# A change to a kernel

A Trainium2 kernel in raw Bass. Each change is traced through the code before it is run; then its result is given, and at the end why.

## The inputs

The reference program's inputs, by name, type and shape:

~~~text
L0_attn_x: float32 [2, 1024, 128]
L0_attn_W_qkv: float32 [128, 384]
L0_attn_b_qkv: float32 [384]
L0_attn_W_proj: float32 [128, 128]
L0_attn_b_proj: float32 [128]
L0_ffn_gate_w: float32 [128, 16]
L0_ffn_gate_b: float32 [16]
L0_ffn_shared_wg: float32 [128, 64]
L0_ffn_shared_wu: float32 [128, 64]
L0_ffn_shared_wd: float32 [64, 128]
L0_ffn_experts_wg: float32 [16, 128, 64]
L0_ffn_experts_wu: float32 [16, 128, 64]
L0_ffn_experts_wd: float32 [16, 64, 128]
~~~

## The kernel

This version passes the check below. Parts that the changes do not touch are left out, as marked.

~~~python
from contextlib import ExitStack
import concourse.bass as bass
import numpy as np
from concourse import mybir
F32 = mybir.dt.float32
F32R = mybir.dt.float32r
BF16 = mybir.dt.bfloat16
ALU = mybir.AluOpType
ACT = mybir.ActivationFunctionType
AX_X = mybir.AxisListType.X
P = 128
B, T, C = 2, 1024, 128
H = 16
DH = C // H
NT = B * T // P
TB = T // P
E = 16
I = 64
NCH = E // 2
SLAB = 512
NS = B * T // SLAB
TPS = SLAB // P
EPS = 1e-5
GH = 4
NG = B * H // GH
SPLIT = ((0, 0), (0, 1), (0, 2), (1, 0), (1, 1), (2, 0))
# ... lines 27 to 36 left out
def bf16_parts(a):
    parts, rest = [], np.asarray(a, np.float64)
    for _ in range(3):
        p = rest.astype(mybir.dt.np(BF16))
        parts.append(p)
        rest = rest - p.astype(np.float64)
    return parts
def constants():
# ... lines 45 to 53 left out
    for h in range(H):
        for p, part in enumerate(bf16_parts(sl[h] * coef)):
            q[p * TB:(p + 1) * TB, h] = part
        for p, part in enumerate(bf16_parts(-sl[h] * coef * away)):
# ... lines 58 to 65 left out
    sel = np.zeros((3, E, NCH, 2, I), bf)
    for e in range(E):
        sel[:, e, e // 2, e % 2, :] = 0.25
    return {
        "identity": np.eye(P, dtype=np.float32),
        "identity_bf": np.eye(P).astype(bf),
        "select": sel.reshape(3 * E, NCH * P),
# ... lines 73 to 80 left out
def allocate(nc, ctx):
    m = Mem()
    def sb(name, cols, dt=F32, rows=P):
        return ctx.enter_context(nc.sbuf_tensor(name, [rows, cols], dt))
    m.x = sb("x", NT * C)[:, :].rearrange("p (n c) -> p n c", n=NT)
    m.q = sb("q_rows", H * T, BF16)
# ... lines 87 to 93 stand in the diff
    m.vcur = sb("v_group", TB * GH * VW)
    m.ident = sb("identity_s", P)
    m.ident_bf = sb("identity_bf_s", P, BF16)
    m.gate_b = sb("gate_b_s", E)
    m.w_proj = sb("w_proj_s", C)
    m.b_proj = sb("b_proj_s", C)
    m.b_qk = sb("b_qk_s", 2)
    m.stats = sb("stats", NT * 6)
    m.mv = sb("mean_var", NT * 2)
    m.rs = sb("rstd", NT * 4)
# ... lines 104 to 109 left out
    m.recip = sb("recip", TB * GH)
    m.bias_loaded = ctx.enter_context(nc.semaphore("bias_loaded"))
    m.rows_0 = ctx.enter_context(nc.semaphore("rows_of_group_0"))
    m.rows = ctx.enter_context(nc.semaphore("rows_of_later_groups"))
    m.decay_loaded = [ctx.enter_context(nc.semaphore(f"decay_loaded_{h}")) for h in range(2)]
# ... lines 115 to 130 stand in the diff
        dve.tensor_scalar(var_eps, mv[:, :, 1], EPS, None, ALU.add).then_inc(var_ready, 1)
        dve.wait_ge(sd_ready, 1)
        link(dve.reciprocal(r, sd))
        link(dve.tensor_tensor(t, r, r, ALU.mult))
# ... lines 135 to 149 stand in the diff
        for s in range(NS):
# ... lines 151 to 164 stand in the diff
    def __call__(self, ins):
        self.done += 1
        ins.then_inc(self.sem, 1)
# ... lines 168 to 175 stand in the diff
        def sb(what, cols, dt=F32):
            return ctx.enter_context(nc.sbuf_tensor(f"{name}_{what}_s", [P, cols], dt))[:, :]
        x_n = sb("x_n", NT * C).rearrange("p (n c) -> p n c", n=NT)
        xT = [sb(f"xT_{k}", NT * P, F32R) for k in ("high", "low")]
        wT = sb("wT", NT * P, BF16)
        sig = sb("sigmoid", NT * 24).rearrange("p (n e) -> p n e", n=NT)
        rep = sb("replaced", NT * 24).rearrange("p (n e) -> p n e", n=NT)
        top = sb("top", NT * 8).rearrange("p (n e) -> p n e", n=NT)
        two = sb("two", NT * 8).rearrange("p (n e) -> p n e", n=NT)
        sums = sb("sums", NT)
        inv = sb("inv", NT)
        wts = sb("wts", NT * E).rearrange("p (n e) -> p n e", n=NT)
        parts = sb("parts", NT * 3 * E, BF16).rearrange("p (n k e) -> p n k e", n=NT, k=3)
        hid = [sb(f"hid{k}", SLAB) for k in range(3)]
        hid_parts = [[sb(f"hid_{k}{c}", SLAB, F32R) for c in range(NCH + 1)] for k in ("high", "low")]
        th = [m.v[:, s * SLAB:(s + 1) * SLAB] for s in range(3)]
        silu = [sb(f"silu{k}", SLAB) for k in range(3)]
        gated = m.vcur[:, 0:SLAB]
        out_sb = m.y[:, 0:SLAB]
        raw_sh, raw_sd, raw_route = m.y[:, 0:2 * I], m.y[:, P:P + C], m.y[:, 2 * P:2 * P + E]
        raws = [(m.v[:, :], m.w_gu, 0, 2 * NCH * P), (raw_sh, m.w_gu, 2 * NCH * P, P),
                (m.vcur[:, :], m.w_dn, 0, NCH * C)]
        ps = m.ps
# ... lines 199 to 213 stand in the diff
        hid_s = sem("hidden")
        hidh_s, hidl_s = sem("hidden_high"), sem("hidden_low")
        down_s = sem("down")
        sum_s = sem("sum")
# ... lines 218 to 232 stand in the diff
                    sp.dma_start(m.ident_bf[:, :], d["identity_bf"]).then_inc(const_s, 16)
                    gate_up = m.v[:, :].rearrange("p (w e i) -> p w e i", w=2, e=E)
                    for w, key in enumerate(("experts_wg", "experts_wu")):
                        sp.dma_start(gate_up[:, w], d[key].rearrange("e d i -> d e i")).then_inc(weights_s, 16)
                    sp.dma_start(raw_sh[:, 0:I], d["shared_wg"]).then_inc(weights_s, 16)
                    sp.dma_start(raw_sh[:, I:2 * I], d["shared_wu"]).then_inc(weights_s, 16)
                    sp.dma_start(m.vcur[:, :].rearrange("p (c k) -> p c k", c=NCH),
                                 d["experts_wd"].rearrange("(c e) i d -> (e i) c d", e=2)).then_inc(weights_s, 16)
                    sp.dma_start(raw_sd[0:I], d["shared_wd"]).then_inc(weights_s, 16)
                    sp.dma_start(m.select[0:3 * E, :], d["select"]).then_inc(weights_s, 16)
                    sp.dma_start(m.q[ROWS_D:ROWS_1, :], d["q_bias"]).then_inc(m.bias_loaded, 16)
                    sp.dma_start(m.k[ROWS_D:ROWS_2, :].rearrange("p (h t) -> p h t", h=H),
                                 d["k_bias"].unsqueeze(1).to_broadcast([ROWS_B + 3, H, T])
                                 ).then_inc(m.bias_loaded, 16)
                if x_out is not None:
                    for s in range(NS):
                        sp.wait_ge(x_s, s + 1)
                        sp.dma_start(x_out[:, s * TPS:(s + 1) * TPS],
                                     m.x[:, s * TPS:(s + 1) * TPS]).then_inc(store_s, 16)
# ... lines 252 to 260 stand in the diff
                        pool.tensor_tensor(part[1][:, at:at + size], raw, part[0][:, at:at + size].bitcast(F32),
                                           ALU.subtract).then_inc(low_s, 1)
                    pool.wait_ge(high_s, len(raws) + 2)
# ... lines 264 to 298 stand in the diff
                    gate = gate_ps[c % 2] if c < NCH else shared_ps[rows]
                    act.activation(th[c % 3][rows], gate, ACT.Tanh, scale=0.5).then_inc(th_s, 1)
                def high(s, c, first):
                    n = s * N + c
                    rows = slice(0, P) if c < NCH else slice(0, I)
                    if not first:
                        act.wait_ge(down_s, n - N + 1)
                    act.wait_ge(hid_s, n + 1)
                    act.activation(hid_parts[0][c][rows], hid[c % 3][rows], ACT.Copy).then_inc(hidh_s, 1)
                def sum_out(s):
                    act.wait_ge(down_s, (s + 1) * N)
                    if not isinstance(s, int) or s > 0:
                        act.wait_ge(turned_s, s)
# ... lines 312 to 317 stand in the diff
                            tanh(s + 1, 0)
                        if c == DOWN_LAG and not first:
# ... lines 320 to 325 stand in the diff
                slab(NS - 1, False, True)
                sum_out(NS - 1)
# ... lines 328 to 362 stand in the diff
                    k = base + s * (2 * NCH + 1) + 2 * c
                    dve.wait_ge(th_s, n + 1)
                    shared = c == NCH
                    rows = slice(0, I) if shared else slice(0, P)
                    gate = shared_ps[rows] if shared else gate_ps[c % 2]
                    dve.scalar_tensor_tensor(silu[c % 3][rows], th[c % 3][rows], 1.0, gate,
                                             ALU.add, ALU.mult).then_inc(link_s, 1)
                    dve.wait_ge(link_s, k + 1)
                    if not isinstance(s, int) or n >= 3:
                        dve.wait_ge(hidl_s, n - 2)
                    if shared:
                        dve.scalar_tensor_tensor(hid[c % 3][rows], silu[c % 3][rows], 0.25, shared_ps[I:2 * I],
                                                 ALU.mult, ALU.mult).then_inc(hid_s, 1)
                        return
                    dve.wait_ge(up_s, s * NCH + c + 1)
                    dve.tensor_tensor(gated, silu[c % 3], up_ps[c % 2], ALU.mult).then_inc(link_s, 1)
# ... lines 379 to 417 stand in the diff
                                        xT[b][:, bass.ts(s, SLAB)], start=(k == 0), stop=(k == 2))
                    return ins
                def products(s, c):
# ... lines 421 to 431 stand in the diff
                        ins = pe.matmul(out_ps, m.w_dn[a][rows, c * C:(c + 1) * C], hid_parts[b][c][rows],
                                        start=(c == 0 and k == 0), stop=(c == NCH and k == 2),
                                        skip_group_check=True)
                    ins.then_inc(down_s, 1)
                def turn(s):
                    pe.wait_ge(sum_s, s + 1)
                    for j in range(TPS):
                        ins = pe.transpose(shared_ps[:, j * P:(j + 1) * P], out_sb[:, j * P:(j + 1) * P],
                                           m.ident[:, :])
                    ins.then_inc(turned_s, 1)
                def slab(s, first, last):
                    for c in range(N):
                        nxt = c + 2
# ... lines 445 to 451 stand in the diff
                            pe.wait_ge(hid_s, s * N + NCH - 1 + nxt - N)
                            products(s + 1, nxt - N)
                        if c >= DOWN_LAG:
                            if c == DOWN_LAG and not first:
                                pe.wait_ge(sum_s, s)
                            down(s, c - DOWN_LAG)
                        elif not first:
# ... lines 459 to 469 stand in the diff
                slab(NS - 1, False, True)
                for c in range(N - DOWN_LAG, N):
                    down(NS - 1, c)
                turn(NS - 1)
ROW_INCS = 16 * 2 * len(RUNS)
def store_q(eng, scratch, parts, b, n, done):
    for k in range(3):
        to = scratch[b, 0, k].rearrange("c t -> (c t)").rearrange(
            "(e g n j t) -> n (e g) j t", e=DH, g=H // GH, n=2, j=GH)[n]
        eng.dma_start(to, parts[:, b, 0, k, n * SLAB:(n + 1) * SLAB]).then_inc(done, 16)
def load_rows(eng, m, scratch, b, g, groups, done):
    size = groups * GH * T
    at = g * GH * T
    for w, rows in enumerate((m.q, m.k)):
        parts = scratch[b, w].rearrange("k (e g) c -> k e (g c)", e=DH)[:, :, at:at + size]
        for lo, hi in RUNS:
            first, step = SPLIT[lo][w], SPLIT[lo + 1][w] - SPLIT[lo][w] if hi - lo > 1 else 1
            assert [x[w] for x in SPLIT[lo:hi]] == [first + step * n for n in range(hi - lo)]
            if step:
                source = parts[first:first + hi - lo]
            else:
                source = parts[first].unsqueeze(0).to_broadcast([hi - lo, DH, size])
            eng.dma_start(rows[lo * DH:hi * DH, at:at + size], source).then_inc(done, 16)
def qkv_phase(nc, m, d, scratch):
    with ExitStack() as ctx:
        def sem(what):
            return ctx.enter_context(nc.semaphore(f"qkv_{what}"))
        def sb(what, cols, dt=F32):
            return ctx.enter_context(nc.sbuf_tensor(f"qkv_{what}_s", [P, cols], dt))[:, :]
        x_n = sb("x_n", NT * C).rearrange("p (n c) -> p n c", n=NT)
        xT = sb("xT", NT * P)
        parts = sb("parts", B * 2 * 3 * T, BF16).rearrange("p (b w k t) -> p b w k t", b=B, w=2, k=3)
# ... lines 502 to 504 left out
        rest = [m.y[:, 0:SLAB], m.y[:, SLAB:2 * SLAB]]
        v = m.v[:, :].rearrange("p (b g t k) -> p b g t k", b=B, g=H // GH, t=TB)
        bank = [m.ps[:, b * 512:(b + 1) * 512] for b in range(8)]
        qk_ps = bank[4:8] + bank[0:4]
        v_ps = bank[4:8]
        link_s = sem("link")
        ln = [link_s, sem("var"), sem("sd"), sem("xn"), sem("xt_psum"), sem("xt"), None]
        xt_ready = ln[5]
        w_s, w_qk_s, qk_s, v_s = sem("weights"), sem("qk_columns"), sem("qk_psum"), sem("v_psum")
        full_s = sem("full")
# ... lines 515 to 521 stand in the diff
            b, at = s * SLAB // T, s * SLAB % T
            return parts[:, b, w, k, at:at + SLAB]
        with nc.Block() as block:
            @block.sync
            def _(sp):
# ... lines 527 to 531 left out
                for b in range(B):
                    for n in range(2):
                        sp.wait_ge(p3_s, 2 * (2 * b + n) + 1)
                        store_q(sp, scratch, parts, b, n, stored[b])
                    sp.wait_ge(p3_s, 4 * (b + 1))
                    sp.dma_start(scratch[b, 1].rearrange("k c t -> c k t"), parts[:, b, 1]).then_inc(stored[b], 16)
# ... lines 538 to 546 left out
            def _(act):
                ln_scalar(act)
                for n, (s, w) in enumerate(order):
                    act.wait_ge(full_s, n + 1)
                    act.activation(part(s, w, 0), rest[n % 2], ACT.Copy).then_inc(p1_s, 1)
                    act.wait_ge(r1_s, n + 1)
                    act.activation(part(s, w, 1), rest[n % 2], ACT.Copy).then_inc(p2_s, 1)
            @block.gpsimd
            def _(pool):
# ... lines 556 to 558 left out
                for n, (s, w) in enumerate(order):
                    pool.wait_ge(p2_s, n + 1)
                    pool.tensor_tensor(part(s, w, 2), rest[n % 2], part(s, w, 1), ALU.subtract).then_inc(p3_s, 1)
            @block.vector
            def _(dve):
                link = Chain(dve, link_s)
                ln_vector(dve, link)
                dve.wait_ge(w_s, w_incs)
                def full(n):
# ... lines 568 to 571 left out
                    dve.tensor_scalar(rest[n % 2], qk_ps[n], m.b_qk[:, w:w + 1], SCALE if w == 0 else 1.0,
                                      ALU.add, ALU.mult).then_inc(full_s, 1)
                full(0)
                for n, (s, w) in enumerate(order):
# ... lines 576 to 578 left out
                    dve.tensor_tensor(rest[n % 2], rest[n % 2], part(s, w, 0), ALU.subtract).then_inc(r1_s, 1)
                for n in range(NT):
                    b, t = divmod(n, TB)
                    if n % TPS == 0:
                        dve.wait_ge(v_s, n // TPS + 1)
                    dve.tensor_tensor(v[:, b, :, t], v_ps[n // TPS][:, n % TPS * P:(n % TPS + 1) * P].rearrange(
                        "p (g k) -> p g k", g=H // GH), b_v.rearrange("p (g k) -> p g k", g=H // GH),
# ... lines 586 to 592 stand in the diff
                for n, (s, w) in enumerate(order):
                    pe.matmul(qk_ps[n], w_qk[:, w * C:(w + 1) * C], xT[:, s * SLAB:(s + 1) * SLAB],
                              start=True, stop=True).then_inc(qk_s, 1)
                for n in range(NT):
                    if n % TPS == 0:
                        pe.wait_ge(full_s, n // TPS + 1)
                    ins = pe.matmul(v_ps[n // TPS][:, n % TPS * P:(n % TPS + 1) * P], xT[:, n * P:(n + 1) * P],
                                    w_qkv[:, 2 * C:3 * C], start=True, stop=True)
                    if n % TPS == TPS - 1:
                        ins.then_inc(v_s, 1)
# ... lines 603 to 605 left out
HALF = TILES // 2
# ... lines 607 to 641 left out
def use(g, what):
    if isinstance(g, int) and g < 1:
        return BEFORE_USES.index(what) if g < 0 else len(BEFORE_USES) + FIRST_USES.index(what)
    order = LAST_USES if isinstance(g, int) and g == NG - 1 else BODY_USES
    return g * len(BODY_USES) + (len(BEFORE_USES) - 1) + order.index(what)
def turn_of(g, what):
    return use(g if isinstance(g, int) else 2, what) % 2
def key_order(i):
    half = TB // 2
# ... lines 651 to 657 left out
def attention_phase(nc, m, d, scratch):
    assert len(BODY_USES) % 2 == 0
    with ExitStack() as ctx:
        def sem(what):
            return ctx.enter_context(nc.semaphore(f"att_{what}"))
        def sb(what, cols, dt=F32):
            return ctx.enter_context(nc.sbuf_tensor(f"att_{what}_s", [P, cols], dt))[:, :]
# ... lines 665 to 670 left out
        parts = m.max_parts[:, :].rearrange("p (k h n) -> p h k n", k=3, h=2)
# ... lines 672 to 676 left out
        link_s = sem("link")
        recip_s = sem("recip")
        top_s = sem("maxima")
        parts_s = sem("max_parts")
# ... lines 681 to 693 left out
        with nc.Block() as block:
            @block.sync
            def _(sp):
# ... lines 697 to 724 left out
            def _(pool):
# ... lines 726 to 730 left out
                def split(g, h):
                    top = m.max_a[:, h * HALF:(h + 1) * HALF]
                    rest = m.max_b[:, h * HALF:(h + 1) * HALF]
                    pool.wait_ge(top_s, 2 * g + h + 1)
                    pool.tensor_tensor(parts[:, h, 1], top, parts[:, h, 0], ALU.subtract)
                    pool.tensor_tensor(rest, top, parts[:, h, 0], ALU.subtract).then_inc(link_s, 1)
                    pool.wait_ge(link_s, 2 * g + h + 1)
                    pool.tensor_tensor(parts[:, h, 2], rest, parts[:, h, 1], ALU.subtract).then_inc(parts_s, 1)
                def body(g, first, last):
                    pool.wait_ge(exp_table_s, 16 * (g + 1))
                    for q in range(QUADS):
# ... lines 742 to 755 left out
                        pool.tensor_tensor(block_, block_, decay_exp.rearrange("p (j t) -> p j t", j=GH),
                                           ALU.mult).then_inc(decay_s, 1)
# ... lines 758 to 763 left out
            def _(act):
                def result(g, h):
                    act.wait_ge(pv_s, g * QUADS + (h + 1) * TB)
                    act.activation(m.y[:, h * SLAB:(h + 1) * SLAB], acc_ps[:, h * SLAB:(h + 1) * SLAB],
                                   ACT.Copy).then_inc(y_s, 1)
# ... lines 769 to 785 left out
            def _(dve):
                def tile(g, b):
# ... lines 788 to 792 left out
                    ps = double[turn]
# ... lines 794 to 803 left out
                def top(g, h, body):
                    dve.wait_ge(d_free_s, use(body, ("tile", LAST_TILE[1 - h])) + 1)
                    half = slice(h * HALF, (h + 1) * HALF)
                    dve.tensor_tensor(parts[:, h, 0], m.max_a[:, half], m.max_b[:, half], ALU.max)
                    dve.tensor_tensor(m.max_a[:, half], m.max_a[:, half], m.max_b[:, half], ALU.max).then_inc(top_s, 1)
# ... lines 809 to 815 left out
                def result(g, h, body, what):
# ... lines 817 to 819 left out
                    ps = double[turn_of(body, what)][:, 0:SLAB].rearrange("p (t j k) -> p t j k", t=TB // 2, j=GH)
                    dve.reciprocal(recip[:, h], ps[:, :, :, DH]).then_inc(recip_s, 1)
                    dve.wait_ge(recip_s, 2 * g + h + 1)
                    dve.tensor_tensor(m.v[:, bass.ts(g, TB * GH * DH)].rearrange(
                        "p (h t j k) -> p h t j k", h=2, t=TB // 2, j=GH)[:, h],
                        ps[:, :, :, 0:DH], recip[:, h].unsqueeze(3).to_broadcast([P, TB // 2, GH, DH]),
                        ALU.mult).then_inc(d_free_s, 1)
# ... lines 827 to 845 left out
            def _(pe):
# ... lines 847 to 850 left out
                def tile(g, b, bank, base):
# ... lines 852 to 857 left out
                    while at < end:
# ... lines 859 to 861 left out
                        ins = pe.matmul(double[turn_of(g, ("tile", b))][:, at * P:(at + size) * P],
# ... lines 863 to 866 left out
                    if bank == 1:
                        ins.then_inc(d_ready_s, 1)
                def maxima(g, h, body):
                    double_free(body, ("maxima", h))
                    pe.wait_ge(parts_s, 2 * g + h + 1)
                    pe.transpose(double[turn_of(body, ("maxima", h))][0:3 * TILES, 0:P // 2].bitcast(BF16),
                                 m.max_parts[:, :], m.ident_bf[:, :]).then_inc(d_ready_s, 1)
                def result(g, h, body, what):
                    double_free(body, what)
                    pe.wait_ge(y_s, 2 * g + h + 1)
                    for t in range(TB // 2):
                        ins = pe.transpose(double[turn_of(body, what)][:, t * P:(t + 1) * P],
                                           m.y[:, h * SLAB + t * P:h * SLAB + (t + 1) * P], m.ident[:, :])
                    ins.then_inc(d_ready_s, 1)
# ... lines 881 to 888 left out
                def pv(g, q):
# ... lines 890 to 898 left out
                    for j in range(GH):
                        ins = pe.matmul(acc_ps[32 * j:32 * (j + 1), n * SLAB:(n + 1) * SLAB], v_group[:, s, j],
                                        probs[:, q % SLOTS, j], start=(q % TB == 0), stop=(q % TB == TB - 1),
                                        skip_group_check=True)
                    ins.then_inc(pv_s, 1)
                base_regs = [pe.alloc_register(f"base_{k}") for k in range(2)]
                def body(g, uses, first):
                    for q in range(QUADS):
# ... lines 907 to 914 left out
                        if q == (TILES - AHEAD) // 2 and ("maxima", 0) in uses:
                            pe.wait_ge(m.rows, ROW_INCS * (2 if first else g))
# ... lines 917 to 919 left out
                        two = [("tile", b) in uses for b in (2 * q, 2 * q + 1)]
# ... lines 921 to 924 left out
                        if two[0]:
                            tile(g, 2 * q, 1, base)
                        if two[1]:
                            tile(g, 2 * q + 1, 0, base)
                        scores(g, q, 2, base[0])
                        if two[1]:
# ... lines 931 to 934 left out
                        elif not first:
# ... lines 936 to 941 left out
                for kind, which in BEFORE_USES:
                    if kind == "tile":
                        for bank in range(2):
                            tile(-1, which, bank, (None, base_of(0)))
# ... lines 946 to 954 left out
def project_phase(nc, m):
    with ExitStack() as ctx:
        def sem(what):
            return ctx.enter_context(nc.semaphore(f"proj_{what}"))
        yT = ctx.enter_context(nc.sbuf_tensor("yT_s", [P, NT * P], F32))[:, :]
        y = ctx.enter_context(nc.sbuf_tensor("y_tiles_s", [P, NT * P], F32))[:, :].rearrange(
            "p (b t g k) -> p b t g k", b=B, g=H // GH, t=TB)
        v = m.v[:, :].rearrange("p (b g t k) -> p b g t k", b=B, g=H // GH, t=TB)
        y_s, turned_s, yt_s, out_s, bias_s, x_s = sem("y"), sem("turned"), sem("yT"), sem("out"), sem("bias"), sem("x")
        with nc.Block() as block:
            @block.scalar
            def _(act):
                for s in range(NS):
                    act.wait_ge(turned_s, s + 1)
                    act.activation(yT[:, s * SLAB:(s + 1) * SLAB], m.ps[:, s * 512:(s + 1) * 512],
                                   ACT.Copy).then_inc(yt_s, 1)
            @block.vector
            def _(dve):
# ... lines 973 to 975 left out
                dve.tensor_tensor(m.x, m.x, m.b_proj[:, :].unsqueeze(1).to_broadcast([P, NT, C]),
                                  ALU.add).then_inc(bias_s, 1)
                dve.wait_ge(bias_s, 1)
                for s in range(NS):
                    dve.wait_ge(out_s, s + 1)
# ... lines 981 to 987 stand in the diff
                    b, t = divmod(n, TB)
                    if t == 0:
                        pe.wait_ge(y_s, b + 1)
                    ins = pe.transpose(m.ps[:, n * P:(n + 1) * P], y[:, b, t].rearrange("p g k -> p (g k)"),
                                       m.ident[:, :])
                    if n % TPS == TPS - 1:
                        ins.then_inc(turned_s, 1)
                pe.wait_ge(m.proj_loaded, 32)
                for n in range(NT):
                    if n % TPS == 0:
                        pe.wait_ge(yt_s, n // TPS + 1)
                    ins = pe.matmul(m.ps[:, 2048 + n * P:2048 + (n + 1) * P], yT[:, n * P:(n + 1) * P],
                                    m.w_proj[:, :], start=True, stop=True)
                    if n % TPS == TPS - 1:
                        ins.then_inc(out_s, 1)
# ... lines 1003 to 1013 stand in the diff
def kernel(**inputs):
    import concourse.bacc as bacc
    from concourse.bass_utils import run_bass_kernel_spmd
    nc = bacc.Bacc("TRN2", target_bir_lowering=False, num_devices=1)
# ... lines 1018 to 1028 left out
    scratch = nc.dram_tensor("parts_dram", (B, 2, 3, C, T), BF16, kind="Internal").ap()
# ... lines 1030 to 1032 left out
~~~

## The check

Each version is built for the chip and then run in the instruction-level simulator with its race detector on. The run must end, and the outputs must be finite and agree with the reference within bounds. A version can fail by a data race, a semaphore race, a deadlock, NaN or inf, wrong values, a read of memory that it has not written, or a refusal by the build. The simulator fills memory that was never written with NaN and refuses most reads of bytes that still belong to an earlier tile.

## Change 1, to the kernel above

~~~diff
--- before.py
+++ after.py
@@ -87,7 +87,7 @@
     m.k = sb("k_rows", H * T, BF16)
     m.w_gu = [sb(f"w_gate_up_{k}", (2 * NCH + 1) * P, F32R) for k in ("high", "low")]
     m.w_dn = [sb(f"w_down_{k}", (NCH + 1) * C, F32R) for k in ("high", "low")]
-    m.w_gate = [sb(f"w_route_{k}", E, F32R) for k in ("high", "low")]
+    m.w_gate = sb("w_route_parts", 2 * E, F32R)
     m.select = sb("select_s", NCH * P, BF16)
     m.v = sb("v_all", NG * TB * GH * DH)
     m.y = sb("y_group", T)
@@ -115,16 +115,25 @@
     m.proj_loaded = ctx.enter_context(nc.semaphore("proj_loaded"))
     m.ps = ctx.enter_context(nc.psum_tensor("psum", [P, 8 * 512], F32))
     return m
-def layer_norm(m, x_n, xT, xT_low, sems):
+def statistics(dve, m, tiles):
+    for n in tiles:
+        ins = dve.bn_stats(m.stats[:, 6 * n:6 * (n + 1)], m.x[:, n])
+    return ins
+def layer_norm(m, x_n, xT, xT_low, sems, with_stats):
     link_sem, var_ready, sd_ready, xn_ready, xt_psum, xt_ready, low_ready = sems
     st = m.stats[:, :].rearrange("p (n c) -> p n c", n=NT)
     mv = m.mv[:, :].rearrange("p (n c) -> p n c", n=NT)
     rs = m.rs[:, :].rearrange("p (k n) -> p k n", k=4)
     var_eps, sd, r, t = rs[:, 0], rs[:, 1], rs[:, 2], rs[:, 3]
-    def on_vector(dve, link):
-        for n in range(NT):
-            last = dve.bn_stats(st[:, n], m.x[:, n])
-        link(last)
+    def on_vector(dve, link, loaded=None):
+        if with_stats < NT:
+            if loaded is None:
+                last = statistics(dve, m, range(with_stats, NT))
+            else:
+                for s in range(NS):
+                    dve.wait_ge(loaded[s], 16)
+                    last = statistics(dve, m, range(s * TPS, (s + 1) * TPS))
+            link(last)
         for n in range(NT):
             last = dve.bn_aggr(mv[:, n], st[:, n])
         link(last)
@@ -135,15 +144,19 @@
         link(dve.tensor_tensor(sd, t, var_eps, ALU.mult))
         link(dve.tensor_scalar(t, sd, -0.5, 1.5, ALU.mult, ALU.add))
         link(dve.tensor_tensor(sd, t, r, ALU.mult))
-        for n in range(NT):
-            dve.tensor_scalar(x_n[:, n], m.x[:, n], mv[:, n, 0:1], sd[:, n:n + 1],
-                              ALU.subtract, ALU.mult).then_inc(xn_ready, 1)
-    def low_on_vector(dve):
         for s in range(NS):
-            cols = slice(s * SLAB, (s + 1) * SLAB)
-            dve.wait_ge(xt_ready, s + 1)
-            dve.tensor_tensor(xT_low[:, cols], m.ps[:, s * 512:(s + 1) * 512], xT[:, cols].bitcast(F32),
-                              ALU.subtract).then_inc(low_ready, 1)
+            for n in range(s * TPS, (s + 1) * TPS):
+                dve.tensor_scalar(x_n[:, n], m.x[:, n], mv[:, n, 0:1], sd[:, n:n + 1],
+                                  ALU.subtract, ALU.mult).then_inc(xn_ready, 1)
+            if xT_low is not None and s > 0:
+                low_on_vector(dve, s - 1)
+        if xT_low is not None:
+            low_on_vector(dve, NS - 1)
+    def low_on_vector(dve, s):
+        cols = slice(s * SLAB, (s + 1) * SLAB)
+        dve.wait_ge(xt_ready, s + 1)
+        dve.tensor_tensor(xT_low[:, cols], m.ps[:, s * 512:(s + 1) * 512], xT[:, cols].bitcast(F32),
+                          ALU.subtract).then_inc(low_ready, 1)
     def on_scalar(act):
         act.wait_ge(var_ready, 1)
         act.activation(sd, var_eps, ACT.Sqrt).then_inc(sd_ready, 1)
@@ -151,14 +164,16 @@
             act.wait_ge(xt_psum, s + 1)
             act.activation(xT[:, s * SLAB:(s + 1) * SLAB], m.ps[:, s * 512:(s + 1) * 512],
                            ACT.Copy).then_inc(xt_ready, 1)
-    def on_tensor(pe):
+    def on_tensor(pe, after):
         for s in range(NS):
-            for j in range(TPS):
-                n = s * TPS + j
+            for n in range(s * TPS, (s + 1) * TPS):
                 pe.wait_ge(xn_ready, n + 1)
                 last = pe.transpose(m.ps[:, n * P:(n + 1) * P], x_n[:, n], m.ident[:, :])
             last.then_inc(xt_psum, 1)
-    return on_vector, low_on_vector, on_scalar, on_tensor
+            if s > 0:
+                after(pe, s - 1)
+        after(pe, NS - 1)
+    return on_vector, on_scalar, on_tensor
 class Chain:
     def __init__(self, eng, sem):
         self.eng, self.sem, self.done = eng, sem, 0
@@ -168,8 +183,9 @@
         self.eng.wait_ge(self.sem, self.done)
 PARTS2 = ((0, 0), (0, 1), (1, 0))
 DOWN_LAG = 2
+ROUTE_AT = 4
 TURN_AT = 3
-def ffn_phase(nc, m, name, d, x_in, x_out):
+def ffn_phase(nc, m, name, d, x_in, x_out, with_stats):
     with ExitStack() as ctx:
         def sem(what):
             return ctx.enter_context(nc.semaphore(f"{name}_{what}"))
@@ -199,15 +215,20 @@
         bank = [ps[:, b * 512:(b + 1) * 512] for b in range(8)]
         gate_ps, up_ps, wt_ps = bank[0:2], bank[2:4], bank[4:6]
         shared_ps, out_ps = bank[6], bank[7]
-        logit_ps = bank[7][:, 0:NT * E].rearrange("p (n e) -> p n e", n=NT)
-        wT_ps = ps[0:3 * E, 4 * 512:6 * 512].bitcast(BF16)
-        x_in_s, const_s, route_s, weights_s = sem("x_in"), sem("const"), sem("route"), sem("weights")
+        logit_ps = bank[7].rearrange("p (n k e) -> p n k e", n=NT, k=2)
+        wT_ps = shared_ps[0:3 * E].bitcast(BF16)
+        halves = [slice(h * NT // 2, (h + 1) * NT // 2) for h in range(2)]
+        x_in_s = [sem(f"x_in_{s}") for s in range(NS)]
+        const_s, route_s, weights_s = sem("const"), sem("route"), sem("weights")
         high_s, low_s = sem("weights_high"), sem("weights_low")
         link_s = sem("link")
         ln = [link_s, sem("var"), sem("sd"), sem("xn"), sem("xt_psum"), sem("xt"), sem("xt_low")]
         xt_ready, xt_low = ln[5], ln[6]
-        logits_s, z_s, tanh_s = sem("logits"), sem("z"), sem("tanh")
+        fill_s = sem("fillers")
+        logits_s, z_s, tanh_s, chosen_s = sem("logits"), sem("z"), sem("tanh"), sem("chosen")
+        route_link_s, parts_link_s = sem("route_link"), sem("parts_link")
         parts_s, wt_psum_s, wt_s = sem("parts"), sem("wt_psum"), sem("wt")
+        residual_s = sem("residual")
         gate_s = sem("gate")
         up_s = sem("up")
         th_s = sem("tanh_gate")
@@ -218,15 +239,15 @@
         turned_s = sem("turned")
         x_s = sem("x_new")
         store_s = sem("store")
-        ln_vector, ln_low, ln_scalar, ln_tensor = layer_norm(m, x_n, xT[0], xT[1], ln)
+        ln_vector, ln_scalar, ln_tensor = layer_norm(m, x_n, xT[0], xT[1], ln, with_stats)
         N = NCH + 1
         with nc.Block() as block:
             @block.sync
             def _(sp):
                 if x_in is not None:
-                    for s in range(2):
-                        sp.dma_start(m.x[:, s * NT // 2:(s + 1) * NT // 2],
-                                     x_in[:, s * NT // 2:(s + 1) * NT // 2]).then_inc(x_in_s, 16)
+                    for s in range(NS):
+                        sp.dma_start(m.x[:, s * TPS:(s + 1) * TPS],
+                                     x_in[:, s * TPS:(s + 1) * TPS]).then_inc(x_in_s[s], 16)
                     sp.dma_start(m.ident[:, :], d["identity"]).then_inc(const_s, 16)
                     sp.dma_start(raw_route, d["gate_w"]).then_inc(route_s, 16)
                     sp.dma_start(m.gate_b[:, :], d["gate_b"].partition_broadcast(P)).then_inc(route_s, 16)
@@ -252,9 +273,11 @@
                     sp.wait_ge(store_s, 16 * NS)
             @block.gpsimd
             def _(pool):
+                pool.memset(two, -1.0)
+                pool.memset(sig, -1.0).then_inc(fill_s, 1)
                 if x_in is not None:
                     pool.wait_ge(high_s, 1)
-                    pool.tensor_tensor(m.w_gate[1][:, :], raw_route, m.w_gate[0][:, :].bitcast(F32),
+                    pool.tensor_tensor(m.w_gate[:, E:2 * E], raw_route, m.w_gate[:, 0:E].bitcast(F32),
                                        ALU.subtract).then_inc(low_s, 1)
                     for n, (raw, part, at, size) in enumerate(raws):
                         pool.wait_ge(high_s, n + 2)
@@ -264,35 +287,63 @@
                     pool.tensor_tensor(m.w_dn[1][0:I, NCH * C:N * C], raw_sd[0:I],
                                        m.w_dn[0][0:I, NCH * C:N * C].bitcast(F32),
                                        ALU.subtract).then_inc(low_s, 1)
-                def slab(s, first):
+                def weights(h):
+                    w, p, rest = wts[:, halves[h]], parts[:, halves[h]], sig[:, halves[h], 0:E]
+                    def scaled():
+                        pool.wait_ge(chosen_s, h + 1)
+                        pool.tensor_tensor(w, w, inv[:, halves[h]].unsqueeze(2).to_broadcast([P, NT // 2, E]),
+                                           ALU.mult).then_inc(parts_link_s, 1)
+                    def first():
+                        pool.wait_ge(parts_link_s, 3 * h + 1)
+                        pool.tensor_copy(p[:, :, 0], w).then_inc(parts_link_s, 1)
+                    def second():
+                        pool.wait_ge(parts_link_s, 3 * h + 2)
+                        pool.tensor_tensor(p[:, :, 1], w, p[:, :, 0], ALU.subtract)
+                        pool.tensor_tensor(rest, w, p[:, :, 0], ALU.subtract).then_inc(parts_link_s, 1)
+                    def third():
+                        pool.wait_ge(parts_link_s, 3 * h + 3)
+                        pool.tensor_tensor(p[:, :, 2], rest, p[:, :, 1], ALU.subtract).then_inc(parts_s, 1)
+                    return [scaled, first, second, third]
+                def residual(s):
+                    tiles = slice(s * TPS, (s + 1) * TPS)
+                    pool.wait_ge(ln[3], NT)
+                    pool.scalar_tensor_tensor(m.x[:, tiles], x_n[:, tiles], 0.5, m.x[:, tiles],
+                                              ALU.mult, ALU.add).then_inc(residual_s, 1)
+                def slab(s, beside):
                     for c in range(N):
                         n = s * N + c
                         rows = slice(0, P) if c < NCH else slice(0, I)
-                        if not first:
+                        if not isinstance(s, int):
                             pool.wait_ge(down_s, n - N + 1)
                         pool.wait_ge(hidh_s, n + 1)
                         pool.tensor_tensor(hid_parts[1][c][rows], hid[c % 3][rows],
                                            hid_parts[0][c][rows].bitcast(F32), ALU.subtract).then_inc(hidl_s, 1)
-                slab(0, True)
+                        for step in beside.get(c, []):
+                            step()
+                for step in weights(0):
+                    step()
+                scaled, first, second, third = weights(1)
+                slab(0, {1: [scaled, first], 2: [second, third],
+                         **{5 + k: [lambda k=k: residual(k)] for k in range(NS)}})
                 with pool.Fori(1, NS) as s:
-                    slab(s, False)
+                    slab(s, {})
             @block.scalar
             def _(act):
                 if x_in is not None:
                     act.wait_ge(route_s, 32)
-                    act.activation(m.w_gate[0][:, :], raw_route, ACT.Copy).then_inc(high_s, 1)
+                    act.activation(m.w_gate[:, 0:E], raw_route, ACT.Copy).then_inc(high_s, 1)
                 ln_scalar(act)
                 if x_in is not None:
                     act.wait_ge(weights_s, 16 * 7)
                     for raw, part, at, size in raws:
                         act.activation(part[0][:, at:at + size], raw, ACT.Copy).then_inc(high_s, 1)
                     act.activation(m.w_dn[0][0:I, NCH * C:N * C], raw_sd[0:I], ACT.Copy).then_inc(high_s, 1)
-                act.wait_ge(z_s, 1)
-                act.activation(wts, wts, ACT.Tanh, scale=0.5).then_inc(tanh_s, 1)
-                for s in range(2):
-                    act.wait_ge(wt_psum_s, s + 1)
-                    act.activation(wT[0:3 * E, s * 1024:(s + 1) * 1024],
-                                   wT_ps[:, s * 1024:(s + 1) * 1024], ACT.Copy).then_inc(wt_s, 1)
+                for h in range(2):
+                    act.wait_ge(z_s, h + 1)
+                    act.activation(wts[:, halves[h]], wts[:, halves[h]], ACT.Tanh, scale=0.5).then_inc(tanh_s, 1)
+                def weights_out(h):
+                    act.wait_ge(wt_psum_s, h + 1)
+                    act.activation(wT[0:3 * E, h * 1024:(h + 1) * 1024], wT_ps, ACT.Copy).then_inc(wt_s, 1)
                 def tanh(s, c):
                     act.wait_ge(gate_s, s * N + c + 1)
                     rows = slice(0, P) if c < NCH else slice(0, I)
@@ -312,6 +363,8 @@
                     act.activation(out_sb, out_ps, ACT.Copy).then_inc(sum_s, 1)
                 def slab(s, first, last):
                     for c in range(N):
+                        if first and c == ROUTE_AT + 1:
+                            weights_out(1)
                         if c + 1 < N:
                             tanh(s, c + 1)
                         elif not last:
@@ -320,6 +373,7 @@
                             sum_out(s - 1)
                         high(s, c, first)
                 tanh(0, 0)
+                weights_out(0)
                 slab(0, True, False)
                 with act.Fori(1, NS - 1) as s:
                     slab(s, False, False)
@@ -328,35 +382,44 @@
             @block.vector
             def _(dve):
                 link = Chain(dve, link_s)
-                if x_in is not None:
-                    dve.wait_ge(x_in_s, 32)
-                ln_vector(dve, link)
-                dve.memset(sig, -1.0)
-                link(dve.memset(two, -1.0))
-                ln_low(dve)
-                link(dve.scalar_tensor_tensor(m.x, x_n, 0.5, m.x, ALU.mult, ALU.add))
+                ln_vector(dve, link, x_in_s if x_in is not None else None)
                 if x_in is not None:
                     dve.wait_ge(route_s, 32)
-                dve.wait_ge(logits_s, 1)
-                dve.tensor_tensor(wts, logit_ps, m.gate_b[:, :].unsqueeze(1).to_broadcast([P, NT, E]),
-                                  ALU.add).then_inc(z_s, 1)
-                dve.wait_ge(tanh_s, 1)
-                link(dve.tensor_scalar(sig[:, :, 0:E], wts, 0.5, 0.5, ALU.mult, ALU.add))
-                for n in range(NT):
-                    ins = dve.max(top[:, n], sig[:, n, 0:E])
-                link(ins)
-                link(dve.tensor_copy(two[:, :, 0:2], top[:, :, 0:2]))
-                for n in range(NT):
-                    ins = dve.match_replace(rep[:, n], two[:, n], sig[:, n], 0.0)
-                link(ins)
-                dve.tensor_tensor(wts, sig[:, :, 0:E], rep[:, :, 0:E], ALU.subtract)
-                link(dve.tensor_tensor(sums, top[:, :, 0], top[:, :, 1], ALU.add))
-                link(dve.reciprocal(inv, sums))
-                link(dve.tensor_tensor(wts, wts, inv.unsqueeze(2).to_broadcast([P, NT, E]), ALU.mult))
-                link(dve.tensor_copy(parts[:, :, 0], wts))
-                link(dve.tensor_tensor(wts, wts, parts[:, :, 0], ALU.subtract))
-                link(dve.tensor_copy(parts[:, :, 1], wts))
-                dve.tensor_tensor(parts[:, :, 2], wts, parts[:, :, 1], ALU.subtract).then_inc(parts_s, 1)
+                route_link = Chain(dve, route_link_s)
+                def logits(h):
+                    w = wts[:, halves[h]]
+                    dve.wait_ge(logits_s, h + 1)
+                    route_link(dve.tensor_tensor(
+                        w, logit_ps[:, halves[h], 1], m.gate_b[:, :].unsqueeze(1).to_broadcast([P, NT // 2, E]),
+                        ALU.add))
+                    dve.tensor_tensor(w, w, logit_ps[:, halves[h], 0], ALU.add).then_inc(z_s, 1)
+                def route(h):
+                    tiles = range(NT)[halves[h]]
+                    def sigmoids():
+                        dve.wait_ge(tanh_s, h + 1)
+                        dve.wait_ge(fill_s, 1)
+                        route_link(dve.tensor_scalar(sig[:, halves[h], 0:E], wts[:, halves[h]], 0.5, 0.5,
+                                                     ALU.mult, ALU.add))
+                    def largest():
+                        for n in tiles:
+                            ins = dve.max(top[:, n], sig[:, n, 0:E])
+                        route_link(ins)
+                        route_link(dve.tensor_copy(two[:, halves[h], 0:2], top[:, halves[h], 0:2]))
+                    def replaced():
+                        for n in tiles:
+                            ins = dve.match_replace(rep[:, n], two[:, n], sig[:, n], 0.0)
+                        route_link(ins)
+                    def chosen():
+                        dve.tensor_tensor(wts[:, halves[h]], sig[:, halves[h], 0:E], rep[:, halves[h], 0:E],
+                                          ALU.subtract)
+                        route_link(dve.tensor_tensor(sums[:, halves[h]], top[:, halves[h], 0],
+                                                     top[:, halves[h], 1], ALU.add))
+                        dve.reciprocal(inv[:, halves[h]], sums[:, halves[h]]).then_inc(chosen_s, 1)
+                    return [sigmoids, largest, replaced, chosen]
+                logits(0)
+                for step in route(0):
+                    step()
+                logits(1)
                 base = link.done
                 def chunk(s, c):
                     n = s * N + c
@@ -379,39 +442,49 @@
                     dve.wait_ge(link_s, k + 2)
                     dve.tensor_tensor(hid[c % 3], gated, wt_ps[c % 2], ALU.mult).then_inc(hid_s, 1)
                 def update(s):
+                    dve.wait_ge(residual_s, NS)
                     dve.wait_ge(turned_s, s + 1)
                     xs = m.x[:, bass.ts(s, TPS)]
                     dve.tensor_tensor(xs, shared_ps.rearrange("p (n c) -> p n c", n=TPS), xs,
                                       ALU.add).then_inc(x_s, 1)
-                def slab(s, first):
+                def slab(s, beside):
                     for c in range(N):
                         chunk(s, c)
-                        if c == TURN_AT + 1 and not first:
+                        if c == TURN_AT + 1 and not isinstance(s, int):
                             update(s - 1)
-                slab(0, True)
+                        for step in beside.get(c, []):
+                            step()
+                sigmoids, largest, replaced, chosen = route(1)
+                slab(0, {0: [sigmoids, largest], 1: [replaced, chosen]})
                 with dve.Fori(1, NS) as s:
-                    slab(s, False)
+                    slab(s, {})
+                if x_out is None:
+                    statistics(dve, m, range((NS - 1) * TPS))
                 update(NS - 1)
             @block.tensor
             def _(pe):
                 if x_in is not None:
                     pe.wait_ge(const_s, 32)
-                ln_tensor(pe)
-                if x_in is not None:
-                    pe.wait_ge(low_s, 1)
-                for n in range(NT):
-                    if n % TPS == 0:
-                        pe.wait_ge(xt_low, n // TPS + 1)
-                    for k, (a, b) in enumerate(PARTS2):
-                        ins = pe.matmul(logit_ps[:, n], xT[b][:, n * P:(n + 1) * P], m.w_gate[a][:, :],
-                                        start=(k == 0), stop=(k == 2))
-                ins.then_inc(logits_s, 1)
-                pe.wait_ge(parts_s, 1)
-                for n in range(NT):
-                    ins = pe.transpose(wT_ps[:, n * P:(n + 1) * P],
-                                       parts[:, n].rearrange("p k e -> p (k e)"), m.ident_bf[:, :])
-                    if n % (NT // 2) == NT // 2 - 1:
-                        ins.then_inc(wt_psum_s, 1)
+                def logits(pe, s):
+                    if x_in is not None and s == 0:
+                        pe.wait_ge(low_s, 1)
+                    pe.wait_ge(xt_low, s + 1)
+                    for n in range(s * TPS, (s + 1) * TPS):
+                        pe.matmul(logit_ps[:, n].rearrange("p k e -> p (k e)"), xT[0][:, n * P:(n + 1) * P],
+                                  m.w_gate[:, :], start=True, stop=False, skip_group_check=True)
+                        ins = pe.matmul(logit_ps[:, n, 0], xT[1][:, n * P:(n + 1) * P], m.w_gate[:, 0:E],
+                                        start=False, stop=True, skip_group_check=True)
+                    if s % 2 == 1:
+                        ins.then_inc(logits_s, 1)
+                ln_tensor(pe, logits)
+                def turn_weights(h):
+                    pe.wait_ge(parts_s, h + 1)
+                    if h == 1:
+                        pe.wait_ge(wt_s, 1)
+                    for n, tile in enumerate(range(NT)[halves[h]]):
+                        ins = pe.transpose(wT_ps[:, n * P:(n + 1) * P],
+                                           parts[:, tile].rearrange("p k e -> p (k e)"), m.ident_bf[:, :])
+                    ins.then_inc(wt_psum_s, 1)
                 def product(out, n_weights, s):
                     for k, (a, b) in enumerate(PARTS2):
                         ins = pe.matmul(out, m.w_gu[a][:, n_weights * P:(n_weights + 1) * P],
@@ -421,11 +494,17 @@
                     if c == NCH:
                         product(shared_ps, 2 * NCH, s).then_inc(gate_s, 1)
                         return
+                    gate_up(s, c)
+                    weights(s, c)
+                def gate_up(s, c):
                     product(gate_ps[c % 2], c, s).then_inc(gate_s, 1)
                     product(up_ps[c % 2], NCH + c, s)
+                def weights(s, c):
                     pe.matmul(wt_ps[c % 2], m.select[0:3 * E, c * P:(c + 1) * P],
                               wT[0:3 * E, bass.ts(s, SLAB)], start=True, stop=True).then_inc(up_s, 1)
                 def down(s, c):
+                    if x_in is not None and isinstance(s, int) and s == c == 0:
+                        pe.wait_ge(low_s, len(raws) + 2)
                     pe.wait_ge(hidl_s, s * N + c + 1)
                     rows = slice(0, P) if c < NCH else slice(0, I)
                     for k, (a, b) in enumerate(PARTS2):
@@ -445,7 +524,9 @@
                         if nxt <= NCH:
                             if nxt < NCH:
                                 pe.wait_ge(hid_s, s * N + nxt - 1)
-                            elif not first:
+                            elif first:
+                                pe.wait_ge(wt_s, 2)
+                            else:
                                 pe.wait_ge(x_s, s)
                             products(s, nxt)
                         elif not last:
@@ -459,11 +540,16 @@
                             down(s - 1, c - DOWN_LAG + N)
                         if c == TURN_AT and not first:
                             turn(s - 1)
+                        if c == ROUTE_AT and first:
+                            turn_weights(1)
                 if x_in is not None:
-                    pe.wait_ge(low_s, len(raws) + 2)
-                pe.wait_ge(wt_s, 2)
+                    pe.wait_ge(low_s, 3)
                 for c in range(2):
-                    products(0, c)
+                    gate_up(0, c)
+                turn_weights(0)
+                pe.wait_ge(wt_s, 1)
+                for c in range(2):
+                    weights(0, c)
                 slab(0, True, False)
                 with pe.Fori(1, NS - 1) as s:
                     slab(s, False, False)
@@ -515,7 +601,7 @@
         p1_s, r1_s, p2_s, p3_s = sem("part1"), sem("rest1"), sem("part2"), sem("part3")
         vdone_s = sem("v_sbuf")
         stored = [sem(f"stored{b}") for b in range(B)]
-        ln_vector, _, ln_scalar, ln_tensor = layer_norm(m, x_n, xT, None, ln)
+        ln_vector, ln_scalar, ln_tensor = layer_norm(m, x_n, xT, None, ln, (NS - 1) * TPS)
         w_incs = 16 * 3
         order = [(s, w) for s in range(NS) for w in range(2)]
         def part(s, w, k):
@@ -586,7 +672,7 @@
                         ALU.add).then_inc(vdone_s, 1)
             @block.tensor
             def _(pe):
-                ln_tensor(pe)
+                ln_tensor(pe, lambda pe, s: None)
                 pe.wait_ge(xt_ready, NS)
                 pe.wait_ge(w_s, w_incs)
                 pe.wait_ge(w_qk_s, 1)
@@ -981,7 +1067,11 @@
                     xs = m.x[:, s * TPS:(s + 1) * TPS]
                     dve.tensor_tensor(xs, m.ps[:, (4 + s) * 512:(5 + s) * 512].rearrange("p (n c) -> p n c", n=TPS),
                                       xs, ALU.add).then_inc(x_s, 1)
+                    if s > 0:
+                        dve.wait_ge(x_s, s)
+                        statistics(dve, m, range((s - 1) * TPS, s * TPS))
                 dve.wait_ge(x_s, NS)
+                statistics(dve, m, range((NS - 1) * TPS, NT))
             @block.tensor
             def _(pe):
                 for n in range(NT):
@@ -1003,11 +1093,11 @@
 def build(nc, d, x_in, out, scratch):
     with ExitStack() as ctx:
         m = allocate(nc, ctx)
-        ffn_phase(nc, m, "ffn1", d, x_in, None)
+        ffn_phase(nc, m, "ffn1", d, x_in, None, 0)
         qkv_phase(nc, m, d, scratch)
         attention_phase(nc, m, d, scratch)
         project_phase(nc, m)
-        ffn_phase(nc, m, "ffn2", d, None, out)
+        ffn_phase(nc, m, "ffn2", d, None, out, NT)
 _INS = ["L0_attn_x", "L0_attn_W_qkv", "L0_attn_b_qkv", "L0_attn_W_proj", "L0_attn_b_proj", "L0_ffn_gate_w",
         "L0_ffn_gate_b", "L0_ffn_shared_wg", "L0_ffn_shared_wu", "L0_ffn_shared_wd", "L0_ffn_experts_wg",
         "L0_ffn_experts_wu", "L0_ffn_experts_wd"]
~~~

### Trace

1. The diff, hunk by hunk.
 - `m.w_gate` becomes one F32R tensor of 32 columns, high then low.
 - `statistics` is split out; `layer_norm` interleaves normalising, `low_on_vector` and a PE callback `after`.
 - `ffn_phase`: `logit_ps` becomes bank 7 as [16, 2, 16]; `wT_ps` moves from banks 4-5 to bank 6; `x_in_s` becomes four semaphores; `fill_s`, `chosen_s`, `route_link_s`, `parts_link_s` and `residual_s` are new.
 - SP loads x in four slabs.
 - Pool gains two memsets, the weight splitting by half, and the residual.
 - ACT does the routing tanh by half, with `weights_out(0)` and `weights_out(1)`.
 - DVE routes by half, half 1 inside slab 0, and `update` waits on `residual_s`.
 - PE issues logits per slab, `turn_weights(h)`, and looser `low_s` waits.
 - QKV, projection and `build` reuse statistics.

2. Shapes of the logits. Bank 7 has 512 words, and 16*2*16 = 512. The first matmul writes 32 columns with `start=True`; the second adds `xT[1]` times `w_gate[:, 0:E]` into `logit_ps[:, n, 0]` with `start=False`. Does the next tile's start spoil the sum? By the Trainium skill's PSUM page the start clears bits of the bank, not data, and tile n is complete by then. DVE adds column groups 1 and 0 and the gate bias. The values close.

3. Layer norm order. DVE: x_n 0, x_n 1, low 0, x_n 2, low 1, x_n 3, low 2, low 3. PE: turn 0, turn 1, logits 0 (`xt_low` 1), turn 2, logits 1, turn 3, logits 2 (`xt_low` 3), logits 3 (`xt_low` 4). ACT copies bank s after `xt_psum` s+1. Transposes use banks 0-3, one slab each, and `low(s)` reads bank s after ACT's `xt_ready` s+1. No cycle and no shared bank here.

4. Bank 7 between DVE and PE. Who may use it while DVE's `logits(0)` runs? `if s % 2 == 1: ins.then_inc(logits_s, 1)` gives value 1 after slab 1 and value 2 after slab 3. DVE ends `ln_vector` with `low_on_vector(dve, NS - 1)`, which raises `xt_low` to 4, and then issues `dve.wait_ge(logits_s, h + 1)` with h = 0, that is >= 1. The read of `logit_ps[:, halves[0], 1]` follows, and a second read of group 0. PE's slab 3 starts on `pe.wait_ge(xt_low, s + 1)` = 4 and writes tiles 12-15 of `logit_ps`, also bank 7. Slab 2 may still be in flight as well. The columns are disjoint (DVE 0-255, PE 256-511), but the bank and all four quadrants are shared. Does any semaphore order them? `route_s` comes from DMA, `logits_s` >= 1 covers slabs 0 and 1 only, and PE waits on nothing from `z_s`. Nothing orders the two. The PSUM page says a TensorE write with a VectorE access in one bank and quadrant at the same time is a collision even at disjoint columns. The former code waited for all 16 tiles before the read. This stays open as a finding.

5. DVE's `logits(1)` waits for `logits_s` 2, after every logit matmul. The next writer of bank 7 is `down(0, 0)`, which waits for `hidl_s` 1, downstream of chunk 0 on DVE, itself after `logits(1)`. Closed.

6. Routing by half. `fill_s` >= 1 covers both Pool memsets, `sig` being second. Each DVE link waits on its own count. `chosen` writes `wts` before the `sums` link, and `inv` carries `chosen_s`. Pool counts `parts_link_s` 1, 2, 3 for h = 0 and 4, 5, 6 for h = 1, with waits 3h+1, 3h+2, 3h+3. `rest` overwrites `sig` of one half after `chosen_s`, when DVE's last reader of that half was ordered by the link. ACT's `z_s` 2 comes from `logits(1)`, issued after `route(0)`, which needs from ACT only `tanh_s` 1. No cycle.

7. Bank 6 as `wT_ps`. Eight transposes of 128 bf16 columns give 1024, one bank. `turn_weights(0)` precedes `weights(0, 0)`; ACT does `tanh(0, 0)` first, whose `gate_s` 1 comes from `gate_up` before the turn. For h = 1, PE at c = 4 issues `products(0, 6)`, needing `hid_s` 5, then `down(0, 2)`, then waits for `parts_s` 2. Pool produces that after `hidl_s` 3 and DVE's chunk 1. ACT reads it at c = 5, after `tanh(0, 5)` at c = 4. At c = 6 PE waits for `wt_s` 2 before `products(0, 8)` rewrites bank 6. Closed.

8. Looser weight waits. `low_s` >= 3 covers the router, the gate/up raw in `m.v` and the shared raw. Does `gated` in `m.vcur` overwrite the down raw that Pool still reads? DVE needs `up_s` 1, hence `wt_s` 1, `parts_s` 1, and Pool issues that after all five `low_s` instructions; each Pool core serves its instructions in order, and completion requires all cores. `down(0, 0)` waits for `low_s` 5, and PE first reads `m.w_dn` there. Closed.

9. Residual. Pool waits for `ln[3]` >= 16, so DVE's reads of `m.x` are over, then adds 0.5 x_n in SBUF, issued at c = 5 to 8 of slab 0. `update(0)`, first reached in slab 1, waits for `residual_s` 4. All operands are in SBUF. The Trainium skill does not say whether Pool takes a `scalar_tensor_tensor`; a small residual doubt.

10. Statistics reuse. In ffn1 the reads of tiles 0-11 follow `update(2)` at c = 4 of slab 3; chunks 5-8 with `link_s` waits on later DVE instructions stand between. QKV computes tiles 12-15, since `with_stats` = 12. In projection trip s waits for `x_s` s before reading slab s-1, and the last four tiles follow `x_s` 4. For ffn2 `with_stats` = 16 skips the pass. Closed.

11. Weighing. Deadlock, values and unwritten reads close for every printed path. The riskiest access is DVE's `logits(0)` read of bank 7 beside PE's slab 3 matmuls, with no line ordering them. The bytes do not overlap, so the failure depends on the bank rule being enforced. The forecast is a PSUM bank conflict in ffn1's router logits, with moderate confidence.

Verdict before the run: it fails with a data race (chance of passing: 42 in 100).

### Result

The version was refused by the build.

~~~text
ValueError: I-114: Engine Pool is invalid for TensorScalarPtr instruction. Must be DVE. A scalar_tensor_tensor runs only on the Vector engine (DVE), and the compiler refuses the program. Use nc.vector.scalar_tensor_tensor
  line 326, in _: slab(0, {1: [scaled, first], 2: [second, third],
  line 322, in slab: step()
  line 327, in <lambda>: **{5 + k: [lambda k=k: residual(k)] for k in range(NS)}})
  line 310, in residual: pool.scalar_tensor_tensor(m.x[:, tiles], x_n[:, tiles], 0.5, m.x[:, tiles],
~~~

## Trying a fix

Step 9 raised this as a doubt. I-114 refuses `pool.scalar_tensor_tensor` in `residual` at line 310, which line 327 calls; only DVE takes the form. The change moved the call to Pool. DVE must issue it, still per slab inside slab 0. It is the only printed Pool use.

~~~diff
--- before.py
+++ after.py
@@ -305,9 +305,4 @@
                         pool.tensor_tensor(p[:, :, 2], rest, p[:, :, 1], ALU.subtract).then_inc(parts_s, 1)
                     return [scaled, first, second, third]
-                def residual(s):
-                    tiles = slice(s * TPS, (s + 1) * TPS)
-                    pool.wait_ge(ln[3], NT)
-                    pool.scalar_tensor_tensor(m.x[:, tiles], x_n[:, tiles], 0.5, m.x[:, tiles],
-                                              ALU.mult, ALU.add).then_inc(residual_s, 1)
                 def slab(s, beside):
                     for c in range(N):
@@ -324,6 +319,5 @@
                     step()
                 scaled, first, second, third = weights(1)
-                slab(0, {1: [scaled, first], 2: [second, third],
-                         **{5 + k: [lambda k=k: residual(k)] for k in range(NS)}})
+                slab(0, {1: [scaled, first], 2: [second, third]})
                 with pool.Fori(1, NS) as s:
                     slab(s, {})
@@ -442,4 +436,9 @@
                     dve.wait_ge(link_s, k + 2)
                     dve.tensor_tensor(hid[c % 3], gated, wt_ps[c % 2], ALU.mult).then_inc(hid_s, 1)
+                def residual(s):
+                    tiles = slice(s * TPS, (s + 1) * TPS)
+                    dve.wait_ge(ln[3], NT)
+                    dve.scalar_tensor_tensor(m.x[:, tiles], x_n[:, tiles], 0.5, m.x[:, tiles],
+                                             ALU.mult, ALU.add).then_inc(residual_s, 1)
                 def update(s):
                     dve.wait_ge(residual_s, NS)
@@ -456,5 +455,6 @@
                             step()
                 sigmoids, largest, replaced, chosen = route(1)
-                slab(0, {0: [sigmoids, largest], 1: [replaced, chosen]})
+                slab(0, {0: [sigmoids, largest], 1: [replaced, chosen],
+                         **{5 + k: [lambda k=k: residual(k)] for k in range(NS)}})
                 with dve.Fori(1, NS) as s:
                     slab(s, {})
~~~

DVE accepts the instruction. `ln[3]` reaches 16 on DVE before slab 0, and `residual_s` reaches 4 at c = 8, before `update(0)` waits for it in slab 1, so no cycle arises. `link_s` is untouched, so the counts in `chunk` hold. The refusal hid the run: step 4's read of bank 7 beside PE's later logits is still unordered and could show if the check tracks banks. That is the main risk. Chance of passing: 72 in 100.

The patched version failed with a data race.

~~~text
PsumBankConflict: PSUM bank conflict (core 0): DVE READ(psum) and the earlier PE WRITE(psum) both use PSUM bank 7, partitions 0-31, and nothing orders them: the earlier instruction is PE instruction #40 and engine DVE is only synchronized with PE instructions through #32. Two engines may not access one 2048-byte PSUM bank within the same 32-partition quadrant at the same time, reads included and whether or not their bytes overlap (here partitions 0-127 on PE and 0-127 on DVE): the bank is one single-ported RAM per partition and the hardware does not arbitrate. On trn2 the NEFF runs to completion and NRT reports TRAINIUM_NC_ERROR_TYPE_PSUM_COLLISION (NRT_EXEC_COMPLETED_WITH_ERR, code 1004), a colliding read can return corrupted data and a colliding Activation or DVE write is mostly dropped; measured for every pairing of a PE write, an Activation read or write and a DVE read or write in one block, clean across quadrants and across banks. Order the two with a semaphore wait, or put them on different banks. (neuron-cc's scheduler fences such pairs, in a pass concourse does not run; Tile 
~~~

### A second try, on top of the first

The first fault is gone; it hid the one that step 4 found. In bank 7, DVE's read of `logit_ps` meets PE instruction #40, while DVE is synchronized only through #32. Counting transposes and matmuls from 1, PE issues 16 transposes and the 16 logit matmuls of slabs 0 and 1 by #32; #33 to #40 are slab 2. `low_on_vector(dve, NS - 1)` orders DVE after the last transposes, and `logits_s` 1 after slab 1, so slab 2 and then slab 3 stay open. The change set this off by reading half 0 at count `h + 1`. Disjoint columns do not help. Both calls of `logits` must wait for count 2, raised after slab 3. The array fills one bank, so a wait is smaller than moving half of it.

~~~diff
--- before.py
+++ after.py
@@ -383,5 +383,5 @@
                 def logits(h):
                     w = wts[:, halves[h]]
-                    dve.wait_ge(logits_s, h + 1)
+                    dve.wait_ge(logits_s, 2)
                     route_link(dve.tensor_tensor(
                         w, logit_ps[:, halves[h], 1], m.gate_b[:, :].unsqueeze(1).to_broadcast([P, NT // 2, E]),
~~~

Count 2 follows the last matmul into bank 7 before `down(0, 0)`, which itself comes after `logits(1)`, so both reads are ordered. PE needs only `xt_low` 4 to reach that count, and DVE raises it before waiting, so no deadlock arises. Routing by half, with half 1 inside slab 0, stays. Banks 0 to 6 are handed over by waits at the printed places. A later fault hidden so far remains the risk. Chance of passing: 84 in 100.

The patched version passed the check.

The run confirms that both faults are gone for the check; the patched version was not run on a chip. The wait cures the bank conflict. Given up are the early read of half 0 and Pool's residual. Half 0 could instead use bank 4, first written in the loop after `pe.wait_ge(wt_s, 1)`.

## Why change 1 failed

Two rules decide. The build's message gives the first: `scalar_tensor_tensor` is for the Vector engine. The old kernel kept to it with `link(dve.scalar_tensor_tensor(m.x, x_n, 0.5, m.x, ALU.mult, ALU.add))`.

The second, on the Trainium skill's PSUM page, keeps two engines off one bank and quadrant at a time, even at disjoint columns. In the old kernel one increment of `logits_s`, after the loop over all tiles, protected DVE's read of bank 7.

On a chip. The build refuses this version, so no program exists and nothing reaches a chip.

The trace in hindsight. Step 9 met the deciding line and left it as "a small residual doubt", though an illegal instruction stops the build before any race can be seen. Step 11 then dropped it from the ranking. The diff gave a warning: the removed `dve.scalar_tensor_tensor` reappears as `pool.scalar_tensor_tensor`, while the other Pool compute instructions printed are `tensor_tensor`, `tensor_copy` and `memset`.

Step 4 was right about a second fault, which the refusal hid. Once the first try let the program run, the check reported that read, beside slab 2, which step 4 had named as possibly still in flight. Step 11's caution about whether the bank rule is enforced is thereby settled.

To carry over. When a change moves a computation from one engine to another, check each moved instruction kind against what the new engine accepts before tracing any race. A `scalar_tensor_tensor` on Pool is refused by the build, and the refusal ranks ahead of every fault that needs a run. It also hides such faults, so a finding about a PSUM bank that two engines share with nothing to order them still holds once the refusal is mended.
